# A change to a kernel

A Trainium2 kernel in raw Bass for eight cores. Each change is traced through the code before it is run; then its result is given, and at the end why.

## The inputs

The reference program's inputs, by name, type and shape, before any split over the cores:

~~~text
L0_attn_u: float32 [2, 1024, 128]
L0_attn_in_proj_w: float32 [776, 128]
L0_attn_conv1d_w: float32 [512, 1, 7]
L0_attn_conv1d_b: float32 [512]
L0_attn_dt_bias: float32 [4]
L0_attn_A_log: float32 [4]
L0_attn_D_w: float32 [4, 256]
L0_attn_D_b: float32 [4]
L0_attn_rms_w: float32 [256]
L0_attn_outproj_w: float32 [128, 256]
L0_ffn_ln1_w: float32 [4, 128]
L0_ffn_ln2_w: float32 [4, 128]
L0_ffn_wq: float32 [4, 128, 1024]
L0_ffn_wk: float32 [4, 128, 256]
L0_ffn_wv: float32 [4, 128, 256]
L0_ffn_wo: float32 [4, 1024, 128]
L0_ffn_wr: float32 [4, 128, 8]
L0_ffn_wg: float32 [4, 8, 128, 256]
L0_ffn_wu: float32 [4, 8, 128, 256]
L0_ffn_wd: float32 [4, 8, 256, 128]
~~~

## The kernel

This version passes the check below. Parts that the changes do not touch are left out, as marked.

~~~python
from contextlib import ExitStack
import numpy as np
import concourse.bass as bass
from concourse import mybir
F32 = mybir.dt.float32
F32R = mybir.dt.float32r
BF16 = mybir.dt.bfloat16
U32 = mybir.dt.uint32
ALU = mybir.AluOpType
ACT = mybir.ActivationFunctionType
AX = mybir.AxisListType
CORES = 8
P = 128
BATCH, SEQ, DM = 2, 1024, 128
SHARE = CORES // BATCH
OWN = SEQ // SHARE
OT = OWN // P
NT = SEQ // P
CW = 512
NCH = SEQ // CW
CT = CW // P
SH, SP, SN = 4, 64, 64
DI = SH * SP
TAPS = 7
PAD = TAPS // 2
CONV_ORDER = [0, 3, 1, 2]
CONV_PE = [3, 2]
RMS_EPS = 1e-5
NCHUNK = NT
NV = 2 * NCHUNK
LAYERS, NH, NKV, HD, FF, NE = 4, 16, 4, 64, 256, 8
LAST = LAYERS - 1
REP = NH // NKV
QW = REP * HD
WQKV = QW + P
WLAY = 2 + NE + NKV * HD
THETA, EPS = 10000.0, 1e-5
CLIP = 100.0
ROT = HD // 2
R_PROB, R_STAGE = 4, 3
LAG_T, LAG_PV, LAG_O, LAG_DOWN = 3, 5, 6, 2
QUADS = [
    (0, 1), (0, 3), (0, 2), (0, 0), (1, 3), (1, 1), (1, 0), (1, 2), (2, 0), (2, 3), (2, 1), (2, 2), (3, 2), (3, 3),
    (3, 0), (3, 1), (0, 5), (0, 6), (0, 4), (0, 7), (1, 7), (1, 4), (1, 6), (1, 5), (2, 7), (2, 6), (2, 5), (2, 4),
    (3, 7), (3, 6), (3, 5), (3, 4),
]
QUADS_LAST = [(0, 0), (1, 0), (0, 1), (1, 1), (2, 0), (2, 1), (3, 1), (3, 0)]
FIRST_HALVES = 2
OWN_QUERIES = {3: (0, 1), 4: (0,), 5: (1,)}
QUERY_SLOTS = 3
BLOCKS = list(dict.fromkeys((g, qt // CT) for g, qt in QUADS))
QKV_GROUPS = [(l, g) for l in range(LAST) for g, _ in BLOCKS] + [(LAST, g) for g in range(NKV)]
START = 71
GAP_LAST, GAP_HALVES, GAP_MOE = 12, 13, 16
POSITIONS = {
# ... lines 56 to 72 left out
POSITIONS_LAST = {
# ... lines 74 to 84 left out
POSITIONS_FIRST = {
# ... lines 86 to 92 left out
def make_schedule():
    slots, lags, first = [], {}, []
    def put(main=None):
        slots.append({"main": main, "side": None, "norm": None, "qk_split": None, "gu_split": None})
    for _ in range(START):
# ... lines 98 to 122 left out
    def stand(k, field, what):
        assert slots[k][field] is None, (k, field, slots[k][field], what)
        slots[k][field] = what
# ... lines 126 to 142 left out
SLOTS, LAGS = make_schedule()
NS = len(SLOTS)
def numbered(what):
    found = [(k, what(s)) for k, s in enumerate(SLOTS) if what(s) is not None]
    return {thing: n for n, (_, thing) in enumerate(found)}, [k for k, _ in found]
def of_kind(field, kind):
    return lambda s: s[field] if s[field] and s[field][0] == kind else None
UNIT, UNIT_SLOT = numbered(of_kind("main", "unit"))
GU, GU_SLOT = numbered(of_kind("main", "gu"))
SIDE, SIDE_SLOT = numbered(lambda s: s["side"])
ITEM, ITEM_SLOT = numbered(of_kind("side", "qk"))
WO, WO_SLOT = numbered(of_kind("side", "wo"))
ROUTER, ROUTER_SLOT = numbered(of_kind("side", "rt"))
VALUES, _ = numbered(of_kind("side", "v"))
NORM, NORM_SLOT = numbered(lambda s: s["norm"])
GU_SPLIT, GU_SPLIT_SLOT = numbered(lambda s: s["gu_split"])
QK_SPLIT, QK_SPLIT_SLOT = numbered(lambda s: s["qk_split"])
UNITS, GUS, ITEMS = list(UNIT), list(GU), list(ITEM)
CHUNKS = [(n, part) for n, u in enumerate(UNITS) for part in range(2 if u[6] > CT else 1)]
CHUNK = {c: n for n, c in enumerate(CHUNKS)}
def last_chunk(n):
    return CHUNK.get((n, 1), CHUNK[n, 0])
def place_scores():
    used, places = [-1] * 4, []
    for n, u in enumerate(UNITS):
        sets = [(b,) for b in range(4)] if u[6] <= CT else [(0, 1), (2, 3)]
        banks = min(sets, key=lambda bs: (max(used[b] for b in bs), bs))
        places.append((banks[0], max(used[b] for b in banks)))
        for b in banks:
            used[b] = n
    return places
SCORES = place_scores()
def first_unit(l):
    return sum(u[1] < l for u in UNITS)
def first_gu(l):
    return sum(m[1] < l for m in GUS)
def out_of(n):
    _, l, g, qt, *_ = UNITS[n]
    return WO["wo", l, g, qt // CT if l < LAST else 0]
def tail(events, at, lag):
    return events[at - lag] if 0 <= at - lag < NS else None
def main_at(k, kind):
    m = SLOTS[k]["main"] if 0 <= k < NS else None
    return m if m and m[0] == kind else None
def side_at(k):
    return SLOTS[k]["side"] if 0 <= k < NS else None
def norm_at(k):
    return SLOTS[k]["norm"] if 0 <= k < NS else None
def items_at(k, stage):
    return [ev for ev in ITEMS if ITEM_SLOT[ITEM[ev]] + LAGS[ev][stage] == k]
def tiles_of(l, w, c):
    return OT if l == LAST and w == 1 else CT
def expert_width(l):
    return OWN if l == LAST else CW
def own_cols(what):
    halves = OWN_QUERIES[what]
    return slice(halves[0] * P, (halves[-1] + 1) * P)
def item_width(what):
    return 2 * P * len(OWN_QUERIES[what]) if what in OWN_QUERIES else CW
def query_slot(l, g, c):
    return g % 2 if l == LAST else (l * len(BLOCKS) + BLOCKS.index((g, c))) % QUERY_SLOTS
def qkv_of(ev):
    _, l, g, _, c = ev
    return l * len(BLOCKS) + (g if l == LAST else BLOCKS.index((g, c)))
def block_of(n):
    _, l, g, qt, *_ = UNITS[n]
    return ((l, g) if l == LAST else (l, BLOCKS.index((g, qt // CT)))), query_slot(l, g, qt // CT)
def scores_before(ev):
    _, l, g, what, c = ev
    if what == 0:
        done = [n for n, u in enumerate(UNITS) if u[1] < l and u[2] == g]
    else:
        block = (l, g) if l == LAST else (l, BLOCKS.index((g, c)))
        done = [n for n in range(len(UNITS)) if block_of(n)[0] < block and block_of(n)[1] == query_slot(l, g, c)]
    return done[-1] + 1 if done else 0
def build(nc, u_tok, u_feat, w_in, conv_w, w_scan_out, rope, rope_own, mask_own, select_own, w_attn, w_o, w_layer,
          w_gate_up, w_down, out):
    with ExitStack() as ctx:
        def sb(name, shape, dt=F32):
            return ctx.enter_context(nc.sbuf_tensor(name, shape, dt))
        def sem(name):
            return ctx.enter_context(nc.semaphore(name))
        x = sb("x", [P, NT, DM])
        x_own = sb("x_own", [P, OT, DM])
        x1_own = sb("x1_own", [P, OT, DM])
# ... lines 228 to 256 left out
        ssq = sb("ssq", [P, NT])
        var = sb("var", [P, NT])
        rstd = sb("rstd", [P, NT])
        mean_var = sb("mean_var", [P, NT, 2])
        bn = sb("bn", [P, 2, 6])
        R_ROW = 32
        negmax = sb("negmax", [P, R_ROW])
        rowsum = sb("rowsum", [P, R_ROW])
        rrow = sb("rrow", [P, R_ROW])
        pr = sb("pr", [P, NT, NE])
        pe_ = sb("pe_", [P, NT, NE])
        top = sb("top", [P, NT, 8])
        topi = sb("topi", [P, NT, 8], U32)
        topif = sb("topif", [P, NT, 8])
        r1 = sb("r1", [P, NT])
        r2 = sb("r2", [P, NT])
        wtop = sb("wtop", [P, NT, 2])
        comb = sb("comb", [P, NT, NE])
        ARENA = 23040
# ... lines 276 to 291 left out
        prob = cut(R_PROB, SEQ, new=True)
        prob_t = cut(2, 2, 2, NT, P)
        v_all = cut(NT, NKV * HD)
        o_t = cut(2, 2, CW)
# ... lines 296 to 298 left out
        SCAN_END = at[0]
# ... lines 300 to 304 left out
        SEQP = SEQ + 2 * PAD
# ... lines 306 to 355 left out
        ps_s = ctx.enter_context(nc.psum_tensor("ps_s", [P, 2, 2 * CW], F32))
        ps_t = ctx.enter_context(nc.psum_tensor("ps_t", [P, 2, CW], F32))
        ps_o = ctx.enter_context(nc.psum_tensor("ps_o", [P, 2, CW], F32))
        def bank(i):
            if i < 4:
                return ps_s[:, i // 2, (i % 2) * CW:(i % 2 + 1) * CW]
            return (ps_t if i < 6 else ps_o)[:, i % 2, :]
        side_bank = bank(7)
        ps_scores = ps_s[:, :, :].rearrange("p a b -> p (a b)")
        def scores_of(n, lo, hi):
            return ps_scores[:, SCORES[n][0] * CW + lo:SCORES[n][0] * CW + hi]
# ... lines 367 to 428 left out
        s_side = sem("s_side")
# ... lines 430 to 443 left out
        s_rp = sem("s_rp")
        s_piece = sem("s_piece")
        s_rs = sem("s_rs")
        s_hi = sem("s_hi")
        s_lo = sem("s_lo")
        s_s = sem("s_s")
        s_m = sem("s_m")
        s_e = sem("s_e")
        s_r = sem("s_r")
        s_p = sem("s_p")
        s_t = sem("s_t")
        s_ev = sem("s_ev")
        s_pv = sem("s_pv")
        s_oe = sem("s_oe")
        s_rmax = sem("s_rmax")
        s_rv = sem("s_rv")
        s_re = sem("s_re")
        s_alone = sem("s_alone")
        s_gu = sem("s_gu")
# ... lines 463 to 470 left out
        def scan_unit(v):
            c, d = v // 2, v % 2
            return c, d, c if d == 0 else NT - 1 - c
        def c_cols(t, d):
            return c_pad[d * SN:(d + 1) * SN, t * P + 2 * d:t * P + 2 * d + P]
        def tiles_done(p):
            return slice(CT - 1 - p, CT + 1 + p, 2 * p + 1)
# ... lines 478 to 481 left out
        def heads(v):
            return v.rearrange("p (h e) -> p h e", h=SH)
        def item_of(buffer, ev):
            _, _, _, what, _ = ev
            place = buffer[:, ITEM[ev] % 2, 0:item_width(what)]
            return place.rearrange("p (a n) -> p a n", a=2) if what in OWN_QUERIES else place
        def item_table(ev, own, full):
            _, _, _, what, c = ev
            if what in OWN_QUERIES:
                return own[:, own_cols(what)].unsqueeze(1).to_broadcast([P, 2, item_width(what) // 2])
            return full[:, c * CW:(c + 1) * CW]
        def times_cosine(engine, ev):
            return engine.tensor_tensor(item_of(ra, ev), item_of(q_sb, ev), item_table(ev, cos_own, cos_t), ALU.mult)
        def times_sine(engine, ev):
            return engine.tensor_tensor(item_of(rb, ev), item_of(rb, ev), item_table(ev, sin_own, sin_t), ALU.mult)
        def by_pool(ev):
            return LAGS[ev][3]
        def high_by_pool(ev):
            return LAGS[ev][4] == 1
        def up_to(ev, has):
            return sum(has(e) for e in ITEMS[:ITEM[ev] + 1])
        def high_parts(ev):
            _, l, g, what, c = ev
            b = query_slot(l, g, c)
            if what == 0:
                return [(k_hi[:, g, c * CW:(c + 1) * CW], lambda v: v)]
            top, bottom = slice(0, HD), slice(HD, P)
            if what not in OWN_QUERIES:
                return [(qs[rows, b, 2 * (what - 1) + h, :], lambda v, rows=rows: v[rows])
                        for h, rows in enumerate((top, bottom))]
            return [(qs[rows, b, 2 * pair + h, own_cols(what)], lambda v, rows=rows, pair=pair: v[rows, pair, :])
                    for h, rows in enumerate((top, bottom)) for pair in range(2)]
        def stream(l, w):
            return x_own if (l, w) == (LAST, 1) else x
        def clips_before(l, w, c):
            return NORM[l, w, c] - NCH
        N_RV = 13
        N_VAR = NT
        @block.sync
        def _(sp):
            sp.dma_start(wsm[:, 0:4 * P], w_in[:, 0:4 * P]).then_inc(s_in, 16)
            sp.dma_start(hT[:, 0:CW], u_feat[:, 0:CW]).then_inc(s_in, 16)
            sp.dma_start(hT[:, CW:SEQ], u_feat[:, CW:SEQ]).then_inc(s_in1, 16)
            sp.dma_start(scan_w[:, 264:], conv_w).then_inc(s_in2, 16)
            sp.dma_start(wsm[:, 4 * P:], w_in[:, 4 * P:]).then_inc(s_in2, 16)
            sp.dma_start(scan_w[:, 0:264], w_scan_out).then_inc(s_in2, 16)
            sp.dma_start(x[:, :, :], u_tok).then_inc(s_u, 16)
            sp.dma_start(cos_t[:, :], rope[0]).then_inc(s_u, 16)
            sp.dma_start(sin_t[:, :], rope[1]).then_inc(s_u, 16)
            sp.dma_start(select[:, :, :], select_own).then_inc(s_own, 16)
            sp.dma_start(cos_own[:, :], rope_own[0]).then_inc(s_own, 16)
            sp.dma_start(sin_own[:, :], rope_own[1]).then_inc(s_own, 16)
            for n, part in enumerate(mask_parts):
                sp.dma_start(part, mask_own[:, n * OWN:(n + 1) * OWN]).then_inc(s_own, 16)
            def load_qkv(i):
                l, g = QKV_GROUPS[i]
                sp.dma_start(wqkv[:, i % 2, :], w_attn[l * NKV + g]).then_inc(s_wqkv[i % 2], 16)
            def load_wo(n):
                _, l, g, _ = list(WO)[n]
                sp.dma_start(wo[:, n % 2, :, :], w_o[l * NKV + g]).then_inc(s_wo[n % 2], 16)
            def load_layer(l):
                sp.dma_start(wlay[:, l % 2, :], w_layer[l]).then_inc(s_wl[l % 2], 16)
            def load_expert(j):
                sp.dma_start(w_stage[:, j % R_STAGE, :], w_gate_up[j // (NCH * NE) * NE + j % NE])\
                    .then_inc(s_we[j % R_STAGE], 16)
            def load_down(l):
                sp.dma_start(wd[:, :, :], w_down[l]).then_inc(s_wd, 16)
            for i in range(2):
                load_qkv(i)
                load_wo(i)
                load_layer(i)
            load_down(0)
            for j in range(R_STAGE):
                load_expert(j)
            for k in range(NS):
                ev = side_at(k - 1)
                if ev and ev[0] == "qk":
                    i, w = ITEM[ev], item_width(ev[3])
                    sp.wait_ge(s_sf, SIDE[ev] + 1)
                    for n in range(P // ROT):
                        to, fr = slice(n * ROT, (n + 1) * ROT), slice((n ^ 1) * ROT, ((n ^ 1) + 1) * ROT)
                        sp.dma_start(rb[to, i % 2, 0:w], q_sb[fr, i % 2, 0:w]).then_inc(s_swap[i % 2], 16)
                i = SLOTS[k]["qk_split"]
                if i is not None and i + 2 < len(QKV_GROUPS):
                    sp.wait_ge(s_qlo, i + 1)
                    load_qkv(i + 2)
                ev = side_at(k)
                if ev and ev[0] == "wo" and WO[ev] + 2 < len(WO):
                    sp.wait_ge(s_side, SIDE[ev] + 1)
                    load_wo(WO[ev] + 2)
                if ev and ev[0] == "rt" and ev[2] == NCH - 1 and ev[1] + 2 < LAYERS:
                    sp.wait_ge(s_side, SIDE[ev] + 1)
                    load_layer(ev[1] + 2)
                j = SLOTS[k]["gu_split"]
                if j is not None and j + R_STAGE < len(GU_SPLIT):
                    sp.wait_ge(s_glo, j + 1)
                    load_expert(j + R_STAGE)
                m = main_at(k - LAG_DOWN, "gu")
                if m and m[1] < LAST and m[2:] == (NCH - 1, NE - 1, 1):
                    sp.wait_ge(s_dn, (GU[m] + 1) // 2)
                    load_down(m[1] + 1)
            for t in range(OT):
                sp.wait_ge(s_fin, t + 1)
                sp.dma_start(out[:, t, :], x_own[:, t, :]).then_inc(s_out, 16)
            sp.wait_ge(s_out, 16 * OT)
        @block.gpsimd
        def _(pool):
            steps = [0]
            def fill(ap, value):
                steps[0] += 1
                pool.memset(ap, value).then_inc(s_cstep, 1)
            def keep(ap, pattern, base, ch, fill_value):
                pool.affine_select(out=ap, in_=ap, compare_op=ALU.is_ge, fill=fill_value, base=base,
                                   pattern=pattern, channel_multiplier=ch).then_inc(s_const, 1)
# ... lines 596 to 616 left out
            for j in CONV_PE:
                pool.tensor_tensor(diag[j], ident[:, :].unsqueeze(1).to_broadcast([P, TAPS, P]),
                                   cw[:, j, :].unsqueeze(2).to_broadcast([P, TAPS, P]), ALU.mult).then_inc(s_diag, 1)
            keep(causal_b[:, :], [[-1, P]], 0, 1, -1e9)
            pool.iota(iota8[:, :], pattern=[[1, NE]], base=0, channel_multiplier=0,
                      allow_small_or_imprecise_dtypes=True).then_inc(s_const, 1)
            def root(n, tiles=slice(0, NT)):
                pool.wait_ge(s_var, n + 1)
                pool.tensor_tensor(rstd[:, tiles], var[:, tiles], neg_half[:, tiles], ALU.pow).then_inc(s_pow, 1)
# ... lines 626 to 628 left out
            for k in range(TAPS):
                if k >= 2:
                    pool.wait_ge(s_pterm, 2 * k - 1)
                pool.tensor_tensor(term if k else dst, proj[:, j, col + k:col + k + n],
                                   cw[:, j, k:k + 1].to_broadcast([P, n]), ALU.mult).then_inc(s_pterm, 1)
                if k:
                    pool.wait_ge(s_pterm, 2 * k)
# ... lines 636 to 690 left out
            def add_expert(m):
                _, l, c, e, _ = GUS[m]
                yi, dst, tiles = m // 2, stream(l, 1), slice(c * CT, c * CT + tiles_of(l, 1, c))
                pool.wait_ge(s_yw, yi + 1)
                if e:
                    pool.wait_ge(s_ya, yi)
                else:
                    pool.wait_ge(s_clip, clips_before(l, 1, c) + 1)
                pool.tensor_tensor(dst[:, tiles, :], dst[:, tiles, :], y_sb[:, yi % 2, 0:tiles_of(l, 1, c), :], ALU.add)\
                    .then_inc(s_ya, 1)
# ... lines 701 to 712 left out
        def _(act):
# ... lines 714 to 764 left out
            for n in range(CT):
                act.wait_ge(s_tr, 2 * n + 1)
                act.activation(xb[:, n, :], bank(2 * n)[:, 0:DI + P], ACT.Copy).then_inc(s_tra, 1)
            def skip(t):
                for h in range(SH):
                    ins = act.activation(y[:, t, h * SP:(h + 1) * SP], xb[:, t, h * SP:(h + 1) * SP], ACT.Copy,
                                         scale=d_t[:, t, h:h + 1])
                ins.then_inc(s_yi, 1)
            def tile_squares(p):
                act.wait_ge(s_yr, NT + 2 * p + 2)
                for t in range(NT)[tiles_done(p)]:
                    ins = act.activation(squares[:, t, :], y[:, t, :], ACT.Square, accum_out=ssq[:, t:t + 1])
                ins.then_inc(s_ssq, 1)
# ... lines 778 to 800 left out
            def side_out(ev):
                kind, i = ev[0], SIDE[ev]
                if kind in ("tr", "selh", "x1", "selx", "v", "qk"):
                    act.wait_ge(s_side, i + 1)
                if kind == "tr":
                    _, l, w, c = ev
                    cols = slice(c * CW, c * CW + tiles_of(l, w, c) * P)
                    n = tiles_of(l, w, c) * P
                    if c == 0 and w == 0:
                        act.wait_ge(s_wl[l % 2], 16 * (l // 2 + 1))
                    act.activation(hT[:, cols], side_bank[:, 0:n], ACT.Copy, scale=wlay[:, l % 2, w:w + 1])\
                        .then_inc(s_hh, 1)
                    act.activation(h_hi[:, cols], side_bank[:, 0:n], ACT.Copy, scale=wlay[:, l % 2, w:w + 1])\
                        .then_inc(s_sf, 1)
                if kind == "selh":
                    cols = slice(ev[1] * P, (ev[1] + 1) * P)
                    act.activation(own_T[:, cols], side_bank[:, 0:P], ACT.Copy, scale=wlay[:, LAST % 2, 0:1])\
                        .then_inc(s_oh, 1)
                    act.activation(own_hi[:, cols], side_bank[:, 0:P], ACT.Copy, scale=wlay[:, LAST % 2, 0:1])\
                        .then_inc(s_sf, 1)
                if kind in ("x1", "selx"):
                    act.wait_ge(s_mask, 1)
                    act.activation((x1_own if kind == "x1" else x_own)[:, ev[1], :], side_bank[:, 0:DM], ACT.Copy)\
                        .then_inc(s_sf, 1)
                if kind == "v":
                    act.activation(v_all[:, 2 * ev[2]:2 * ev[2] + 2, :],
                                   side_bank.rearrange("p (t n) -> p t n", t=2), ACT.Copy).then_inc(s_sf, 1)
                if kind == "qk":
                    n = ITEM[ev]
                    if n >= 2:
                        act.wait_ge(s_rs, n - 1)
                    w = item_width(ev[3])
                    act.activation(q_sb[:, n % 2, 0:w], side_bank[:, 0:w], ACT.Copy).then_inc(s_sf, 1)
            def high(ev):
                if high_by_pool(ev):
                    return
                act.wait_ge(s_rs, ITEM[ev] + 1)
                if scores_before(ev):
                    act.wait_ge(s_s, scores_before(ev))
                for out_piece, piece in high_parts(ev):
                    ins = act.activation(out_piece, piece(item_of(ra, ev)), ACT.Copy)
                ins.then_inc(s_hi, 1)
            def quad_out(n):
                j = n // 4
                ring, col = out_of(n) % 2, UNITS[n][3] % CT * P
                act.wait_ge(s_pv, j + 1)
                if out_of(n) >= 2:
                    act.wait_ge(s_side, SIDE[list(WO)[out_of(n) - 2]] + 1)
                act.activation(o_t[:, ring, :, col:col + P],
                               ps_o[:, 0, j % 2 * 2 * P:(j % 2 + 1) * 2 * P].rearrange("p (a n) -> p a n", a=2),
                               ACT.Copy).then_inc(s_oe, 1)
            def transposed_out(n):
                quad, p, hh, nk = n // 4 % 2, UNITS[n][4], UNITS[n][5], UNITS[n][6]
                for part in range(2 if nk > CT else 1):
                    ch = CHUNK[n, part]
                    k0, k1 = part * CT, min(nk, part * CT + CT)
                    act.wait_ge(s_t, ch + 1)
                    if n // 4 >= 2:
                        act.wait_ge(s_pv, n // 4 - 1)
                    act.activation(prob_t[:, quad, p, hh, k0:k1, :],
                                   ps_t[:, ch % 2, 0:(k1 - k0) * P].rearrange("p (k n) -> p k n", n=P),
                                   ACT.Copy).then_inc(s_ev, 1)
            def exponentials(n):
                l, w = UNITS[n][1], UNITS[n][6] * P
                act.wait_ge(s_m, n + 1)
                if n >= R_PROB:
                    act.wait_ge(s_t, last_chunk(n - R_PROB) + 1)
                if l > 0 and n == first_unit(l) + 1:
                    act.wait_ge(s_dn, first_gu(l) // 2 - 1)
# ... lines 870 to 873 left out
                act.activation(prob[:, n % R_PROB, 0:w], scores_of(n, 0, w), ACT.Exp,
                               bias=negmax[:, n % R_ROW:n % R_ROW + 1],
                               accum_out=rowsum[:, n % R_ROW:n % R_ROW + 1]).then_inc(s_e, 1)
            def gate(m):
                _, l, c, e, fh = GUS[m]
                n = expert_width(l)
                act.wait_ge(s_gu, m + 1)
                if m >= 2:
                    act.wait_ge(s_a, m - 1)
                if m < first_gu(l) + 2:
                    act.wait_ge(s_t, last_chunk(first_unit(l + 1) - R_PROB) + 1)
                act.activation(sg[:, m % 2, 0:n], bank(m % 2 * 2)[:, 0:n], ACT.Silu).then_inc(s_sg, 1)
            def weigh_expert(m):
# ... lines 887 to 898 left out
            def router_exp(ev):
                _, l, c = ev
                tiles = slice(c * CT, c * CT + tiles_of(l, 1, c))
                act.wait_ge(s_rv, ROUTER[ev] * N_RV + 1)
                act.activation(pe_[:, tiles, :], pe_[:, tiles, :], ACT.Exp).then_inc(s_re, 1)
            def qk_high(i):
                act.wait_ge(s_wqkv[i % 2], 16 * (i // 2 + 1))
                done = [ev for ev in ITEMS if qkv_of(ev) == i - 2]
                if done:
                    act.wait_ge(s_side, SIDE[done[-1]] + 1)
                act.activation(wqk_hi[:, i % 2, 0:QW], wqkv[:, i % 2, 0:QW], ACT.Copy)
                act.activation(wqk_hi[:, i % 2, QW:], wqkv[:, i % 2, QW:], ACT.Copy, scale=HD ** -0.5).then_inc(s_qhi, 1)
            def expert_high(j):
                act.wait_ge(s_we[j % R_STAGE], 16 * (j // R_STAGE + 1))
                if j >= 2:
                    act.wait_ge(s_gu, 2 * (j - 1))
                act.activation(wg_hi[:, j % 2, :], w_stage[:, j % R_STAGE, :], ACT.Copy).then_inc(s_ghi, 1)
            act.wait_ge(s_own, 80)
            for n, part in enumerate(mask_parts):
                ins = act.activation(mask_b[:, n * OWN:(n + 1) * OWN], part, ACT.Copy)
            ins.then_inc(s_mask, 1)
            for k in range(NS):
                u = main_at(k - LAG_O, "unit")
                if u and UNIT[u] % 4 == 3:
                    quad_out(UNIT[u])
                if side_at(k - 1):
                    side_out(side_at(k - 1))
                if SLOTS[k]["gu_split"] is not None:
                    expert_high(SLOTS[k]["gu_split"])
                if SLOTS[k]["qk_split"] is not None:
                    qk_high(SLOTS[k]["qk_split"])
                if main_at(k, "gu"):
                    gate(GU[main_at(k, "gu")])
                u = main_at(k - LAG_T, "unit")
# ... lines 933 to 944 left out
        def _(dve):
            vs = [0]
            def step(ins):
                vs[0] += 1
                ins.then_inc(s_vs, 1)
                dve.wait_ge(s_vs, vs[0])
# ... lines 951 to 974 left out
            dve.wait_ge(s_dte, 1)
            dve.tensor_scalar(dt_u[:, :, :], dt_e[:, :, :], 1.0, None, ALU.add).then_inc(s_one, 1)
            dve.wait_ge(s_one, 1)
            step(dve.tensor_scalar(dt_z[:, :, :], dt_u[:, :, :], 1.0, None, ALU.is_equal))
# ... lines 979 to 1011 left out
            def own_products(v):
                return bank(4 + v % 2).rearrange("p (a q e) -> p a q e", a=2, q=4)[:, :, 0:4:3, :]
            def by_pairs(ap):
                return ap.rearrange("p (a b e) -> p a b e", a=2, b=2)
# ... lines 1016 to 1039 left out
            def tile_variances(p):
                dve.wait_ge(s_ssq, p + 1)
                dve.tensor_scalar(var[:, tiles_done(p)], ssq[:, tiles_done(p)], 1.0 / DI, RMS_EPS, ALU.mult, ALU.add)\
                    .then_inc(s_var, 1)
            def gated(p):
                dve.wait_ge(s_pow, p + 1)
                dve.wait_ge(s_zs, NT // 2)
                for t in range(NT)[tiles_done(p)]:
                    ins = dve.scalar_tensor_tensor(out=y[:, t, :], in0=y[:, t, :], scalar=rstd[:, t:t + 1],
                                                   in1=gates[:, t, :], op0=ALU.mult, op1=ALU.mult)
                ins.then_inc(s_un, 1)
# ... lines 1051 to 1067 left out
            def moments(src, tiles):
                for t in range(NT)[tiles]:
                    step(dve.bn_stats(bn[:, t % 2, :], src[:, t, :]))
                    step(dve.bn_aggr(mean_var[:, t, :], bn[:, t % 2, :]))
                dve.tensor_scalar(var[:, tiles], mean_var[:, tiles, 1], EPS, None, ALU.add).then_inc(s_var, 1)
            def normalise(src, t):
                return dve.tensor_scalar(src[:, t, :], src[:, t, :], mean_var[:, t, 0:1], rstd[:, t:t + 1],
                                         ALU.subtract, ALU.mult)
# ... lines 1076 to 1090 left out
            def clip(src, tiles):
                clips[0] += 1
                dve.tensor_scalar(src[:, tiles, :], src[:, tiles, :], -CLIP, CLIP, ALU.max, ALU.min)\
                    .then_inc(s_clip, 1)
                dve.wait_ge(s_clip, clips[0])
            def norm_squares(l, w, c):
                src, n, q = stream(l, w), tiles_of(l, w, c), NORM[l, w, c]
                tiles = slice(c * CT, c * CT + n)
                if w:
                    dve.wait_ge(s_sf, SIDE["wo", l, NKV - 1, c] + 1)
                elif l:
                    dve.wait_ge(s_ya, GU["gu", l - 1, c, NE - 1, 1] // 2 + 1)
                if l or w:
                    clip(src, tiles)
                if q >= 1:
                    before = [i for ev, i in SIDE.items() if ev[0] in ("tr", "selh") and SIDE_SLOT[i] < NORM_SLOT[q]]
                    dve.wait_ge(s_side, before[-1] + 1)
                for t in range(n):
                    ins = dve.tensor_tensor_reduce(out=hn[:, t, :], in0=src[:, c * CT + t, :], in1=src[:, c * CT + t, :],
# ... lines 1110 to 1114 left out
            def norm_scale(l, w, c):
                src, n, q = stream(l, w), tiles_of(l, w, c), NORM[l, w, c]
                tiles = slice(c * CT, c * CT + n)
                dve.wait_ge(s_pow, N_VAR + q + 1)
                dve.tensor_tensor(hn[:, 0:n, :], src[:, tiles, :],
                                  rstd[:, tiles].unsqueeze(2).to_broadcast([P, n, DM]), ALU.mult).then_inc(s_hn, 1)
            def side_add(ev):
                _, l, g, c = ev
                dst, n = stream(l, 1), tiles_of(l, 1, c)
                dve.wait_ge(s_side, SIDE[ev] + 1)
                tiles = slice(c * CT, c * CT + n)
                dve.tensor_tensor(dst[:, tiles, :], side_bank[:, 0:n * P].rearrange("p (t d) -> p t d", t=n),
                                  dst[:, tiles, :], ALU.add).then_inc(s_sf, 1)
            def norm_low(ev):
                kind, i = ev[0], SIDE[ev]
                dve.wait_ge(s_sf, i + 1)
                if kind == "tr":
                    _, l, w, c = ev
                    cols = slice(c * CW, c * CW + tiles_of(l, w, c) * P)
                    dve.tensor_tensor(h_lo[:, cols], hT[:, cols], h_hi[:, cols].bitcast(F32), ALU.subtract)\
                        .then_inc(s_hl, 1)
                else:
                    cols = slice(ev[1] * P, (ev[1] + 1) * P)
                    dve.tensor_tensor(own_lo[:, cols], own_T[:, cols], own_hi[:, cols].bitcast(F32), ALU.subtract)\
                        .then_inc(s_ol, 1)
            def multiply(ev):
                i = ITEM[ev]
                if by_pool(ev) == 2:
                    return
                dve.wait_ge(s_sf, SIDE[ev] + 1)
                if i >= 2:
                    dve.wait_ge(s_lo, i - 1)
                ins = times_cosine(dve, ev)
                if by_pool(ev) == 0:
                    dve.wait_ge(s_swap[i % 2], 64 * (i // 2 + 1))
                    ins = times_sine(dve, ev)
                ins.then_inc(s_rc, 1)
            def low(ev):
                _, l, g, what, c = ev
                cols, b = slice(c * CW, (c + 1) * CW), query_slot(l, g, c)
                if high_by_pool(ev):
                    dve.wait_ge(s_rs, ITEM[ev] + 1)
                else:
                    dve.wait_ge(s_hi, up_to(ev, lambda e: not high_by_pool(e)))
                if what == 0:
                    ins = dve.tensor_tensor(k_lo[:, g, cols], item_of(ra, ev), k_hi[:, g, cols].bitcast(F32), ALU.subtract)
                else:
                    for p in range(2) if what in OWN_QUERIES else (what - 1,):
                        src = item_of(ra, ev)[:, p, :] if what in OWN_QUERIES else item_of(ra, ev)
                        dst = own_cols(what) if what in OWN_QUERIES else slice(0, CW)
                        for h in range(2):
                            own, other = slice(h * HD, (h + 1) * HD), slice((1 - h) * HD, (2 - h) * HD)
                            ins = dve.tensor_tensor(qs[other, b, 2 * p + h, dst], src[own],
                                                    qs[own, b, 2 * p + h, dst].bitcast(F32), ALU.subtract)
                ins.then_inc(s_lo, 1)
            def maximum(n):
                dve.wait_ge(s_s, n + 1)
                dve.tensor_reduce(negmax[:, n % R_ROW:n % R_ROW + 1], scores_of(n, 0, UNITS[n][6] * P), AX.X, ALU.max,
                                  negate=True).then_inc(s_m, 1)
            def probabilities(n):
                r = n % R_ROW
                dve.wait_ge(s_e, n + 1)
                dve.reciprocal(rrow[:, r:r + 1], rowsum[:, r:r + 1]).then_inc(s_r, 1)
                dve.wait_ge(s_r, n + 1)
                ap = prob[:, n % R_PROB, 0:UNITS[n][6] * P]
                dve.tensor_scalar(ap, ap, rrow[:, r:r + 1], None, ALU.mult).then_inc(s_p, 1)
            def half(m):
                _, l, c, e, fh = GUS[m]
                n, yi = expert_width(l), m // 2
                dve.wait_ge(s_sg, m + 1)
                if yi >= 2:
                    dve.wait_ge(s_dn, yi - 1)
                if m < first_gu(l) + 4:
                    dve.wait_ge(s_t, last_chunk(first_unit(l + 1) - R_PROB + 1 + yi % 2) + 1)
                dve.tensor_tensor(a_t[:, yi % 2, fh, 0:n], sg[:, m % 2, 0:n], bank(m % 2 * 2 + 1)[:, 0:n], ALU.mult)\
                    .then_inc(s_a, 1)
            def router_first(ev):
                _, l, c = ev
                n = tiles_of(l, 1, c)
                tiles, i = slice(c * CT, c * CT + n), ROUTER[ev]
                logits = side_bank[:, 0:n * NE].rearrange("p (t e) -> p t e", e=NE)
                dve.wait_ge(s_side, SIDE[ev] + 1)
                dve.tensor_reduce(r1[:, tiles], logits, AX.X, ALU.max).then_inc(s_rmax, 1)
                dve.wait_ge(s_rmax, i + 1)
                dve.tensor_tensor(pe_[:, tiles, :], logits, r1[:, tiles].unsqueeze(2).to_broadcast([P, n, NE]),
                                  ALU.subtract).then_inc(s_rv, 1)
                dve.wait_ge(s_rv, i * N_RV + 1)
                dve.sem_inc(s_sf, 1)
            def router_rest(ev):
                _, l, c = ev
                n = tiles_of(l, 1, c)
                tiles, i = slice(c * CT, c * CT + n), ROUTER[ev]
                rv = [1]
                def rstep(ins, alone=False):
                    rv[0] += 1
                    ins.then_inc(s_rv, 1)
                    dve.wait_ge(s_rv, i * N_RV + rv[0])
                    if alone:
                        dve.sem_inc(s_alone, 1)
                def wide(ap, m):
                    return ap.unsqueeze(2).to_broadcast([P, n, m])
                dve.wait_ge(s_re, i + 1)
                rstep(dve.tensor_reduce(r2[:, tiles], pe_[:, tiles, :], AX.X, ALU.add))
                rstep(dve.reciprocal(r2[:, tiles], r2[:, tiles]))
                rstep(dve.tensor_tensor(pr[:, tiles, :], pe_[:, tiles, :], wide(r2[:, tiles], NE), ALU.mult), alone=True)
                for t in range(c * CT, c * CT + n):
                    ins = dve.max(top[:, t, :], pr[:, t, :])
                rstep(ins, alone=True)
                for t in range(c * CT, c * CT + n):
                    ins = dve.max_index(topi[:, t, :], top[:, t, :], pr[:, t, :])
                rstep(ins)
                rstep(dve.tensor_copy(topif[:, tiles, :], topi[:, tiles, :]))
                rstep(dve.tensor_tensor(r1[:, tiles], top[:, tiles, 0], top[:, tiles, 1], ALU.add))
                rstep(dve.reciprocal(r1[:, tiles], r1[:, tiles]))
                rstep(dve.tensor_tensor(wtop[:, tiles, :], top[:, tiles, 0:2], wide(r1[:, tiles], 2), ALU.mult))
                iob = iota8[:, :].unsqueeze(1).to_broadcast([P, n, NE])
                dve.tensor_tensor(comb[:, tiles, :], iob, topif[:, tiles, 0:1].to_broadcast([P, n, NE]), ALU.is_equal)
                rstep(dve.tensor_tensor(pr[:, tiles, :], iob, topif[:, tiles, 1:2].to_broadcast([P, n, NE]),
                                        ALU.is_equal))
                dve.tensor_tensor(comb[:, tiles, :], comb[:, tiles, :], wtop[:, tiles, 0:1].to_broadcast([P, n, NE]),
                                  ALU.mult)
                rstep(dve.tensor_tensor(pr[:, tiles, :], pr[:, tiles, :], wtop[:, tiles, 1:2].to_broadcast([P, n, NE]),
                                        ALU.mult))
                rstep(dve.tensor_tensor(comb[:, tiles, :], comb[:, tiles, :], pr[:, tiles, :], ALU.add))
                assert rv[0] == N_RV
            def qk_low(i):
                dve.wait_ge(s_qhi, i + 1)
                dve.tensor_tensor(wqk_lo[:, i % 2, 0:QW], wqkv[:, i % 2, 0:QW], wqk_hi[:, i % 2, 0:QW].bitcast(F32),
                                  ALU.subtract)
                dve.scalar_tensor_tensor(out=wqk_lo[:, i % 2, QW:], in0=wqkv[:, i % 2, QW:], scalar=HD ** -0.5,
                                         in1=wqk_hi[:, i % 2, QW:].bitcast(F32), op0=ALU.mult, op1=ALU.subtract)\
                    .then_inc(s_qlo, 1)
            def expert_low(j):
                dve.wait_ge(s_ghi, j + 1)
                dve.tensor_tensor(wg_lo[:, j % 2, :], w_stage[:, j % R_STAGE, :], wg_hi[:, j % 2, :].bitcast(F32),
                                  ALU.subtract).then_inc(s_glo, 1)
            for k in range(NS):
                if norm_at(k - 1):
                    norm_scale(*norm_at(k - 1))
                ev = side_at(k - 1)
                if ev and ev[0] == "wo":
                    side_add(ev)
                if ev and ev[0] == "rt":
                    router_first(ev)
                if main_at(k, "unit"):
                    maximum(UNIT[main_at(k, "unit")])
                if norm_at(k):
                    norm_squares(*norm_at(k))
                ev = side_at(k - 2)
                if ev and ev[0] in ("tr", "selh"):
                    norm_low(ev)
                for ev in items_at(k, 2):
                    low(ev)
                if main_at(k - 1, "unit"):
                    probabilities(UNIT[main_at(k - 1, "unit")])
                ev = side_at(k - 3)
                if ev and ev[0] == "rt":
                    router_rest(ev)
                for ev in items_at(k, 0):
                    multiply(ev)
                if main_at(k, "gu"):
                    half(GU[main_at(k, "gu")])
                if SLOTS[k]["gu_split"] is not None:
                    expert_low(SLOTS[k]["gu_split"])
# ... lines 1279 to 1288 left out
        def _(pe):
# ... lines 1290 to 1311 left out
            def convolve(i):
                j, col, n = conv_pe[i]
                for k in range(TAPS):
                    ins = pe.matmul(bank(4 + i)[:, 0:n], diag[j][:, k, :], proj[:, j, col + k:col + k + n],
                                    start=(k == 0), stop=(k == TAPS - 1))
                ins.then_inc(s_cpe, 1)
# ... lines 1318 to 1356 left out
            def decays(v):
                c, d, t = scan_unit(v)
                rows = slice(d * SN, (d + 1) * SN)
                if v >= 2:
                    pe.wait_ge(s_dec, v - 1)
                    pe.wait_ge(s_mix, v - 1)
                pe.matmul(bank(v % 2), unit_rows[:, v:v + 1].to_broadcast([P, P]),
                          cum_heads.rearrange("p h t -> p (h t)"), start=True, stop=False)
                pe.matmul(bank(v % 2), ident_b[:, :], order_b[:, d, :].unsqueeze(1).to_broadcast([P, SH, P]),
                          start=False, stop=True)
                pe.matmul(bank(2 + v % 2)[:, 0:P], xbT[rows, 2, t * P:(t + 1) * P], c_cols(t, d),
                          start=True, stop=True).then_inc(s_eg, 1)
# ... lines 1369 to 1394 left out
            def transpose_gated(p):
                pe.wait_ge(s_un, p + 1)
                if p >= 2:
                    pe.wait_ge(s_une, p - 1)
                for k, t in enumerate(range(NT)[tiles_done(p)]):
                    for j in range(2):
                        ins = pe.transpose(bank(unt_banks[p])[:, (k * 2 + j) * P:(k * 2 + j + 1) * P],
                                           y[:, t, j * P:(j + 1) * P], ident[:, :])
                ins.then_inc(s_unt, 1)
# ... lines 1404 to 1415 left out
            def split_product(dst, w_hi, w_lo, hi, lo):
                pe.matmul(dst, w_hi, hi, start=True, stop=False)
                pe.matmul(dst, w_hi, lo, start=False, stop=False)
                return pe.matmul(dst, w_lo, hi, start=False, stop=True)
            def fill_side(ev):
# ... lines 1421 to 1460 left out
                if kind == "wo":
                    _, l, g, c = ev
                    n = WO[ev]
                    pe.wait_ge(s_wo[n % 2], 16 * (n // 2 + 1))
                    pe.wait_ge(s_oe, max(m for m in range(len(UNITS)) if out_of(m) == n) // 4 + 1)
                    for t in range(tiles_of(l, 1, c)):
                        for p in range(2):
                            ins = pe.matmul(side_bank[:, t * P:(t + 1) * P], o_t[:, n % 2, p, t * P:(t + 1) * P],
                                            wo[:, n % 2, p, :], start=(p == 0), stop=(p == 1))
                if kind == "rt":
                    _, l, c = ev
                    pe.wait_ge(s_hh, NORM[l, 1, c] + 1)
                    for t in range(tiles_of(l, 1, c)):
                        col = (c * CT + t) * P
                        ins = pe.matmul(side_bank[:, t * NE:(t + 1) * NE], hT[:, col:col + P],
                                        wlay[:, l % 2, 2:2 + NE], start=True, stop=True)
                ins.then_inc(s_side, 1)
            def scores(n):
                _, l, g, qt, p, hh, nk = UNITS[n]
# ... lines 1480 to 1489 left out
                if before >= 0:
                    pe.wait_ge(s_e, before + 1)
                if l > 0 and before < first_unit(l):
                    pe.wait_ge(s_a, first_gu(l) - (SCORES[n][0] < 2 and nk <= CT))
# ... lines 1494 to 1501 left out
                    ins = pe.matmul(dst, q, k_lo[:, g, k0 * P:k0 * P + w], start=False, stop=not last)
                    if last:
                        cols, mask = ((k0 * P, k0 * P + w), mask_b)
                        if l < LAST:
                            cols, mask = (qt * P, (qt + 1) * P), causal_b
                        ins = pe.matmul(scores_of(n, *cols), ident_b[:, :], mask[:, :], start=False, stop=True)
                ins.then_inc(s_s, 1)
            def transposes(n):
                l, nk = UNITS[n][1], UNITS[n][6]
                pe.wait_ge(s_p, n + 1)
                for part in range(2 if nk > CT else 1):
                    ch = CHUNK[n, part]
                    if ch >= 2:
                        pe.wait_ge(s_ev, ch - 1)
                    if l > 0 and ch < CHUNK[first_unit(l), 0] + 2:
                        pe.wait_ge(s_yw, first_gu(l) // 2)
                    for k in range(part * CT, min(nk, part * CT + CT)):
                        ins = pe.transpose(ps_t[:, ch % 2, k % CT * P:(k % CT + 1) * P],
                                           prob[:, n % R_PROB, k * P:(k + 1) * P], ident[:, :])
                    ins.then_inc(s_t, 1)
            def times_values(n):
# ... lines 1523 to 1525 left out
                if j >= 1:
                    pe.wait_ge(s_oe, j)
                pe.wait_ge(s_sf, SIDE["v", l, (nk - 1) // 2] + 1)
                for kt in range(nk):
                    for hh in range(2):
                        ins = pe.matmul(
# ... lines 1532 to 1534 left out
                            start=(kt == 0), stop=(kt == nk - 1))
                ins.then_inc(s_pv, 1)
            def gate_up(m):
                _, l, c, e, fh = GUS[m]
# ... lines 1539 to 1543 left out
                if m < first_gu(l) + 2:
                    pe.wait_ge(s_e, first_unit(l + 1))
                cols = slice(c * CW, c * CW + n)
                for k in range(2):
# ... lines 1548 to 1581 left out
def layouts(a, core):
# ... lines 1583 to 1590 left out
    w_in = np.concatenate([np.concatenate([xs, bc])[perm], z, dt, dt[:SH]]).T
# ... lines 1592 to 1594 left out
    def rows(v):
        return np.broadcast_to(v[None], (P, v.size))
    small = np.concatenate([cw, cb, rms, rows(a["L0_attn_dt_bias"]), rows(a["L0_attn_dt_bias"]),
                            rows(a["L0_attn_A_log"]), rows(a["L0_attn_A_log"]), rows(a["L0_attn_D_b"]),
                            np.tile(np.eye(SH, dtype=np.float32), (P // SH, 1)),
                            np.tile(np.repeat(np.eye(NV, dtype=np.float32), SH, axis=0), (2, 1))], axis=1)
# ... lines 1601 to 1606 left out
    rope = np.stack([np.concatenate([c, c, c, c]), np.concatenate([-s, s, -s, s])]).astype(np.float32)
    places = SHARE * np.arange(P) + share
    own = np.concatenate([ch * CW + places for ch in range(NCH)])
    rope_own = rope[:, :, own]
    mask_own = np.where(np.arange(CW)[None] <= places[:, None], 0.0, -1e9).astype(np.float32)
    select_own = (np.arange(CW)[:, None] == places[None]).astype(np.float32).reshape(CT, P, P).transpose(1, 0, 2)
# ... lines 1613 to 1616 left out
    w_o = a["L0_ffn_wo"].reshape(LAYERS, NKV, 2, P, DM).transpose(0, 1, 3, 2, 4).reshape(LAYERS * NKV, P, 2, DM)
# ... lines 1618 to 1625 left out
    }
def kernel(**inputs):
    import concourse.bacc as bacc
    from concourse.bass_utils import run_bass_kernel_spmd
    a = {k: np.asarray(v) for k, v in inputs.items()}
    maps = [{n: np.ascontiguousarray(v) for n, v in layouts(a, core).items()} for core in range(CORES)]
    nc = bacc.Bacc("TRN2", target_bir_lowering=False, num_devices=CORES)
    aps = {n: nc.dram_tensor(n, v.shape, F32, kind="ExternalInput").ap() for n, v in maps[0].items()}
    out = nc.dram_tensor("out", (P, OT, DM), F32, kind="ExternalOutput").ap()
    build(nc, out=out, **aps)
    r = run_bass_kernel_spmd(nc, maps, core_ids=list(range(CORES)))
    each = np.stack([r.results[core]["out"] for core in range(CORES)]).reshape(BATCH, SHARE, P, OT, DM)
    return each.transpose(0, 3, 2, 1, 4).reshape(BATCH, SEQ, DM)
~~~

## The check

Each version is built for the chip and then run in the instruction-level simulator with its race detector on. The run must end, and the outputs must be finite and agree with the reference within bounds. A version can fail by a data race, a semaphore race, a deadlock, NaN or inf, wrong values, a read of memory that it has not written, or a refusal by the build. The simulator fills memory that was never written with NaN and refuses most reads of bytes that still belong to an earlier tile.

## Change 1, to the kernel above

~~~diff
--- before.py
+++ after.py
@@ -38,7 +38,7 @@
 CLIP = 100.0
 ROT = HD // 2
 R_PROB, R_STAGE = 4, 3
-LAG_T, LAG_PV, LAG_O, LAG_DOWN = 3, 5, 6, 2
+LAG_T, LAG_ROW, LAG_PV, LAG_O, LAG_DOWN = 3, 3, 5, 6, 2
 QUADS = [
     (0, 1), (0, 3), (0, 2), (0, 0), (1, 3), (1, 1), (1, 0), (1, 2), (2, 0), (2, 3), (2, 1), (2, 2), (3, 2), (3, 3),
     (3, 0), (3, 1), (0, 5), (0, 6), (0, 4), (0, 7), (1, 7), (1, 4), (1, 6), (1, 5), (2, 7), (2, 6), (2, 5), (2, 4),
@@ -215,7 +215,7 @@
         block = (l, g) if l == LAST else (l, BLOCKS.index((g, c)))
         done = [n for n in range(len(UNITS)) if block_of(n)[0] < block and block_of(n)[1] == query_slot(l, g, c)]
     return done[-1] + 1 if done else 0
-def build(nc, u_tok, u_feat, w_in, conv_w, w_scan_out, rope, rope_own, mask_own, select_own, w_attn, w_o, w_layer,
+def build(nc, recips, u_tok, u_feat, w_in, conv_w, w_scan_out, rope, rope_own, mask_own, select_own, w_attn, w_o, w_layer,
           w_gate_up, w_down, out):
     with ExitStack() as ctx:
         def sb(name, shape, dt=F32):
@@ -263,6 +263,7 @@
         negmax = sb("negmax", [P, R_ROW])
         rowsum = sb("rowsum", [P, R_ROW])
         rrow = sb("rrow", [P, R_ROW])
+        r_out = sb("r_out", [P, 2, 2, P])
         pr = sb("pr", [P, NT, NE])
         pe_ = sb("pe_", [P, NT, NE])
         top = sb("top", [P, NT, 8])
@@ -450,7 +451,8 @@
         s_m = sem("s_m")
         s_e = sem("s_e")
         s_r = sem("s_r")
-        s_p = sem("s_p")
+        s_row = [sem("s_row0"), sem("s_row1")]
+        s_wide = [sem("s_wide0"), sem("s_wide1")]
         s_t = sem("s_t")
         s_ev = sem("s_ev")
         s_pv = sem("s_pv")
@@ -553,7 +555,26 @@
             load_down(0)
             for j in range(R_STAGE):
                 load_expert(j)
+            def recips_out(j):
+                sp.wait_ge(s_r, j + 1)
+                if j >= 2:
+                    sp.wait_ge(s_oe, j - 1)
+                col = 4 * j % R_ROW
+                with nc.allow_non_contiguous_dma(reason="a row of each head from a column"):
+                    sp.dma_start(recips[j % 2].rearrange("p h q -> q (p h)"), rrow[:, col:col + 4])\
+                        .then_inc(s_row[j % 2], 16)
+            def recips_in(j):
+                sp.wait_ge(s_row[j % 2], 16 * (j // 2 + 1))
+                for hh in range(2):
+                    sp.dma_start(r_out[hh * HD:(hh + 1) * HD, j % 2, :, :],
+                                 recips[j % 2, :, hh, :].unsqueeze(0).to_broadcast([HD, 2, P])).then_inc(s_wide[j % 2], 16)
             for k in range(NS):
+                u = main_at(k - 1, "unit")
+                if u and UNIT[u] % 4 == 3:
+                    recips_out(UNIT[u] // 4)
+                u = main_at(k - LAG_ROW, "unit")
+                if u and UNIT[u] % 4 == 3:
+                    recips_in(UNIT[u] // 4)
                 ev = side_at(k - 1)
                 if ev and ev[0] == "qk":
                     i, w = ITEM[ev], item_width(ev[3])
@@ -840,15 +861,6 @@
                 for out_piece, piece in high_parts(ev):
                     ins = act.activation(out_piece, piece(item_of(ra, ev)), ACT.Copy)
                 ins.then_inc(s_hi, 1)
-            def quad_out(n):
-                j = n // 4
-                ring, col = out_of(n) % 2, UNITS[n][3] % CT * P
-                act.wait_ge(s_pv, j + 1)
-                if out_of(n) >= 2:
-                    act.wait_ge(s_side, SIDE[list(WO)[out_of(n) - 2]] + 1)
-                act.activation(o_t[:, ring, :, col:col + P],
-                               ps_o[:, 0, j % 2 * 2 * P:(j % 2 + 1) * 2 * P].rearrange("p (a n) -> p a n", a=2),
-                               ACT.Copy).then_inc(s_oe, 1)
             def transposed_out(n):
                 quad, p, hh, nk = n // 4 % 2, UNITS[n][4], UNITS[n][5], UNITS[n][6]
                 for part in range(2 if nk > CT else 1):
@@ -918,9 +930,6 @@
                 ins = act.activation(mask_b[:, n * OWN:(n + 1) * OWN], part, ACT.Copy)
             ins.then_inc(s_mask, 1)
             for k in range(NS):
-                u = main_at(k - LAG_O, "unit")
-                if u and UNIT[u] % 4 == 3:
-                    quad_out(UNIT[u])
                 if side_at(k - 1):
                     side_out(side_at(k - 1))
                 if SLOTS[k]["gu_split"] is not None:
@@ -1171,13 +1180,20 @@
                 dve.wait_ge(s_s, n + 1)
                 dve.tensor_reduce(negmax[:, n % R_ROW:n % R_ROW + 1], scores_of(n, 0, UNITS[n][6] * P), AX.X, ALU.max,
                                   negate=True).then_inc(s_m, 1)
-            def probabilities(n):
-                r = n % R_ROW
-                dve.wait_ge(s_e, n + 1)
-                dve.reciprocal(rrow[:, r:r + 1], rowsum[:, r:r + 1]).then_inc(s_r, 1)
-                dve.wait_ge(s_r, n + 1)
-                ap = prob[:, n % R_PROB, 0:UNITS[n][6] * P]
-                dve.tensor_scalar(ap, ap, rrow[:, r:r + 1], None, ALU.mult).then_inc(s_p, 1)
+            def row_recips(j):
+                dve.wait_ge(s_e, 4 * j + 4)
+                col = 4 * j % R_ROW
+                dve.reciprocal(rrow[:, col:col + 4], rowsum[:, col:col + 4]).then_inc(s_r, 1)
+            def quad_out(n):
+                j = n // 4
+                ring, col = out_of(n) % 2, UNITS[n][3] % CT * P
+                dve.wait_ge(s_wide[j % 2], 32 * (j // 2 + 1))
+                dve.wait_ge(s_pv, j + 1)
+                if out_of(n) >= 2:
+                    dve.wait_ge(s_side, SIDE[list(WO)[out_of(n) - 2]] + 1)
+                dve.tensor_tensor(o_t[:, ring, :, col:col + P],
+                                  ps_o[:, 0, j % 2 * 2 * P:(j % 2 + 1) * 2 * P].rearrange("p (a n) -> p a n", a=2),
+                                  r_out[:, j % 2, :, :], ALU.mult).then_inc(s_oe, 1)
             def half(m):
                 _, l, c, e, fh = GUS[m]
                 n, yi = expert_width(l), m // 2
@@ -1249,6 +1265,9 @@
                 dve.tensor_tensor(wg_lo[:, j % 2, :], w_stage[:, j % R_STAGE, :], wg_hi[:, j % 2, :].bitcast(F32),
                                   ALU.subtract).then_inc(s_glo, 1)
             for k in range(NS):
+                u = main_at(k - LAG_O, "unit")
+                if u and UNIT[u] % 4 == 3:
+                    quad_out(UNIT[u])
                 if norm_at(k - 1):
                     norm_scale(*norm_at(k - 1))
                 ev = side_at(k - 1)
@@ -1265,8 +1284,9 @@
                     norm_low(ev)
                 for ev in items_at(k, 2):
                     low(ev)
-                if main_at(k - 1, "unit"):
-                    probabilities(UNIT[main_at(k - 1, "unit")])
+                u = main_at(k - 1, "unit")
+                if u and UNIT[u] % 4 == 3:
+                    row_recips(UNIT[u] // 4)
                 ev = side_at(k - 3)
                 if ev and ev[0] == "rt":
                     router_rest(ev)
@@ -1508,7 +1528,7 @@
                 ins.then_inc(s_s, 1)
             def transposes(n):
                 l, nk = UNITS[n][1], UNITS[n][6]
-                pe.wait_ge(s_p, n + 1)
+                pe.wait_ge(s_e, n + 1)
                 for part in range(2 if nk > CT else 1):
                     ch = CHUNK[n, part]
                     if ch >= 2:
@@ -1632,7 +1652,8 @@
     nc = bacc.Bacc("TRN2", target_bir_lowering=False, num_devices=CORES)
     aps = {n: nc.dram_tensor(n, v.shape, F32, kind="ExternalInput").ap() for n, v in maps[0].items()}
     out = nc.dram_tensor("out", (P, OT, DM), F32, kind="ExternalOutput").ap()
-    build(nc, out=out, **aps)
+    recips = nc.dram_tensor("recips", (2, 2, 2, P), F32, kind="Internal").ap()
+    build(nc, recips, out=out, **aps)
     r = run_bass_kernel_spmd(nc, maps, core_ids=list(range(CORES)))
     each = np.stack([r.results[core]["out"] for core in range(CORES)]).reshape(BATCH, SHARE, P, OT, DM)
     return each.transpose(0, 3, 2, 1, 4).reshape(BATCH, SEQ, DM)
~~~

### Trace

1. The hunks in order.
- `LAG_ROW` = 3 joins the lags.
- `build` gains a positional `recips`.
- New SBUF `r_out` [P, 2, 2, P] F32.
- `s_p` goes; `s_row[2]` and `s_wide[2]` come.
- SP gains `recips_out` (`rrow` to DRAM `recips[j % 2]`) and `recips_in` (`recips` to `r_out`), at the head of each slot.
- ACT loses `quad_out` and its call.
- DVE loses `probabilities`; it gains `row_recips` (four columns, `s_r` now per quad) and `quad_out` (`ps_o` times `r_out` into `o_t`).
- DVE's calls: `quad_out` first in the slot, `row_recips` where `probabilities` stood.
- PE's `transposes` waits on `s_e`.
- `kernel` makes internal DRAM `recips` (2, 2, 2, P).

2. New names and operands. `build(nc, recips, out=out, **aps)` binds `recips` positionally and the rest by name. `r_out` costs 2*2*128*4 = 2048 bytes per partition; the total cannot be formed because the `sb` allocations are partly left out. Net semaphores are +3. The DVE multiply takes one PSUM input and one SBUF input; the Trainium skill forbids only a second tensor input from PSUM, and GpSimd and DMA stay away from PSUM here. All operands start at partition 0 and have shape [128, 2, 128]. The operands are legal.

3. Does the arithmetic survive the move? Previously each probability row was scaled before transposition. Now the output column of query q must be scaled by 1/rowsum(q). `rrow[:, col:col + 4]` has q on partitions; the store view is `"p h q -> q (p h)"`, shape [128, 4], strides 1 and 128, so column i goes to (p, h) = (i // 2, i % 2). The load puts `recips[j % 2, :, hh, :]` on partitions hh*64 to hh*64+63 as [64, 2, 128]. In `quad_out` the axis `a` of `ps_o` is the pair and the partition half is the head, matching `r_out[:, j % 2, p, q]`, provided a quad's units come in the order (p, hh) = 00, 01, 10, 11. That order is set in `make_schedule`, and the placement in `times_values`; both are left out. Unscaled exponentials are at most 1 after the row maximum is subtracted, so nothing overflows. No printed line contradicts the layout.

4. First trips of the round trip. For j = 0, `row_recips` waits `s_e` >= 4, writes columns 0..3 and makes `s_r` 1. SP waits `s_r` >= 1, stores, and `s_row[0]` becomes 16; `recips_in(0)` waits 16, issues two loads, and `s_wide[0]` becomes 32; `quad_out` waits 32. For j = 1 the same values appear on index 1, with columns 4..7. For j = 2, `sp.wait_ge(s_oe, j - 1)` waits 1; then `s_row[0]` goes to 32 and `s_wide[0]` to 64, and the waits are 16*2 and 32*2. Every DMA wait is for the full count, as the Trainium skill requires before data counts as landed.

5. Can two generations share a count? The first increment for j+2 on either parity follows `s_oe` >= j+1. That is the completion of `quad_out(j)`, which itself waited for both loads of j, and those followed the `s_row` wait. So the same chain protects the DRAM row (the loads have finished reading) and `r_out[j % 2]` (DVE has finished reading). A load cannot overtake its store because SP waits `s_row` before issuing it. The two loads of one quad write disjoint halves and are awaited together.

6. Ring reuse in `rrow` and `rowsum`. j = 8 returns to columns 0..3. DVE's `quad_out(0)` comes six slots after unit 3; unit 35 is at least 32 slots after it. Its `s_wide` wait implies `s_row`, hence the store has read `rrow`, and implies `s_r`, hence the reciprocal has read `rowsum`. ACT writes `rowsum` column 0 again for unit 32 only after `s_m` >= 33, issued by DVE after `quad_out(0)`. `negmax` is covered too: `row_recips(0)` waits `s_e` >= 4 before `maximum(32)` on DVE. No second same-engine reader of `rrow` remains, so losing DVE's wait on `s_r` exposes no stale read.

7. Waits removed with `probabilities`. PE formerly learned from `s_p` that `prob` was scaled. Its only writer in attention is now `exponentials`, whose completion is `s_e`, and `transposes` waits n+1 there. ACT overwrites slot n % 4 after `s_t` of n - 4. `scores` still waits `s_e`, which follows `s_m`, so the score bank is free of both readers. The `a_t` and `sg` guards use `s_t`, still raised after the transposes.

8. Waits removed from ACT. `s_pv` in the old `quad_out` ordered later ACT writes after the value products. `transposed_out` keeps its own: `s_pv` >= n//4 - 1. Does `weigh_expert` lean on the missing one? Its lines are left out. The skill says matmuls complete in program order, so any down product on PE issued after the last quad's products carries that fact. The `s_side` wait for `o_t` moved with the code to DVE.

9. PSUM bank 6. `quad_out(j)` reads half j % 2 of `ps_o[:, 0]` after `s_pv` >= j+1. PE's next quad writes the other half of the same bank, where the skill warns that a different address still collides; but `times_values` waits `s_oe` >= j before its matmuls, so quad j+1 waits for this read. Side products use bank 7.

10. Can the queues cycle? Let S be the slot of a quad's fourth unit. `row_recips` is in DVE slot S+1, the store in SP slot S+1, the loads in S+3, `quad_out` in S+6. SP's `s_oe` wait needs `quad_out(j-2)`, at most slot S-8+6 = S-2 since units take separate slots. SP's other printed waits in slots up to S+3 (`s_sf`, `s_qlo`, `s_side`, `s_glo`, `s_dn`) name work of slots no later than that. In DVE slot S+1, `multiply` needs a swap that SP issues behind its `s_r` wait; `row_recips` precedes `multiply` there, so a same-slot swap is reachable. The lags of `low` are set in `make_schedule`, unseen. For the last quad the six-slot tail was already used by ACT's `quad_out`.

11. Weighing. The riskiest access is `recips_out(j)` overwriting the DRAM row and, through `recips_in`, `r_out`; `sp.wait_ge(s_oe, j - 1)` closes it together with DVE's `s_wide` wait. Left open are, among others, the unseen unit order inside a quad and the unseen space total. The printed lines show no fault, so a pass is forecast.

Verdict before the run: it passes the check (chance of passing: 81 in 100).

### Result

The version passed the check. It also gave the right result on a Trainium2 chip.

## Why change 1 passed

A near version deadlocked:

~~~text
DeadlockException: Deadlock detected!
simulate(): machine quiescent with 27 timeline(s) still parked — deadlock:
  Core 0: DVE waits for PE, PE waits for DVE.
  Core 0: DVE is stuck at I-10416 (TensorTensor, kernel.py:1135): s_side (Sem162) is 155 and
~~~

From that version to this one:

~~~diff
--- before.py
+++ after.py
@@ -1266,4 +1266,7 @@
                                   ALU.subtract).then_inc(s_glo, 1)
             for k in range(NS):
+                u = main_at(k - LAG_O, "unit")
+                if u and UNIT[u] % 4 == 3:
+                    quad_out(UNIT[u])
                 if norm_at(k - 1):
                     norm_scale(*norm_at(k - 1))
@@ -1285,7 +1288,4 @@
                 if u and UNIT[u] % 4 == 3:
                     row_recips(UNIT[u] // 4)
-                u = main_at(k - LAG_O, "unit")
-                if u and UNIT[u] % 4 == 3:
-                    quad_out(UNIT[u])
                 ev = side_at(k - 3)
                 if ev and ev[0] == "rt":
~~~

The easiest place to break is the position of `quad_out` on DVE's queue. PE's "wo" product waits `s_oe` for the last quad it needs, and that count now comes from DVE. `side_add` then makes DVE wait for the product: `dve.wait_ge(s_side, SIDE[ev] + 1)`. So if a "wo" stands one slot before its last quad's `quad_out`, both fall in the same DVE slot, and `quad_out` must come first. The passing version puts it at the head of the slot, before `side_add`, as ACT had it before `side_out`.

The near version differs only there: `quad_out` stood after `row_recips`, hence after `side_add`. Its message says DVE and PE wait for each other, with DVE stuck at a TensorTensor on `s_side`, at 155. Counting from the marked left-out lines puts that statement in `side_add`. PE's instruction is not printed; likely it is the "wo" wait on `s_oe`, which the `quad_out` parked behind `side_add` would raise. The exact slots come from `make_schedule`, partly left out.

The rule comes from the code and the message: an in-order queue must not wait for a product before issuing the work that feeds it. The near version on a chip: not run.

The trace in hindsight. The forecast was right. Step 10 came nearest, but it placed `quad_out` only by slot and checked SP waits and `multiply`; it missed the order of `quad_out` and `side_add` within a DVE slot, the point on which the near version deadlocked. Step 11 therefore named another risk, the reuse of `recips` and `r_out`. Step 3 left the unit order inside a quad open, step 2 the space total, step 8 `weigh_expert` and step 10 the lags of `low`. The build and simulator pass settles them for the checker, and the correct chip result supports the value layout there.

To carry over. When a step moves to another engine's in-order queue, compare its place inside the slot with every wait already on that queue, and put it ahead of any wait whose producer needs it, as `quad_out` before `side_add` here.
